# A change to a kernel

A Trainium2 kernel in raw Bass for eight cores. Each change is traced through the code before it is run; then its result is given, and at the end why.

## The inputs

From the reference program:

~~~python
kernel_name = 'mk_prb_d1_jaxref_2048_850e49'
def setup_inputs(seed: int = 0):
    np.random.seed(seed)
    _w = jnp.asarray
    def _L0_attn_setup():
        import jax, jax.numpy as jnp
        import numpy as np
        EMBED_DIM = 2048
        NUM_HEADS = 16
        HEAD_DIM = EMBED_DIM // NUM_HEADS
        KV_C = 512
        Q_C = 1536
        B, S = (2, 2048)
        SCALE = 1.0 / np.sqrt(HEAD_DIM)
        key = jax.random.key(seed)
        ks = jax.random.split(key, 6)
        init = lambda k, shape: jax.random.normal(k, shape, dtype=jnp.float32) / np.sqrt(shape[1])
        return {'x': jax.random.normal(ks[0], (B, S, EMBED_DIM), dtype=jnp.float32), 'w_dq': init(ks[1], (Q_C, EMBED_DIM)), 'w_uq': init(ks[2], (NUM_HEADS * HEAD_DIM, Q_C)), 'w_dkv': init(ks[3], (KV_C, EMBED_DIM)), 'w_ukv': init(ks[4], (2 * NUM_HEADS * HEAD_DIM, KV_C)), 'w_out': init(ks[5], (EMBED_DIM, EMBED_DIM))}
    _L0_attn_in = _L0_attn_setup()
    def _L0_ffn_setup():
        import jax, jax.numpy as jnp
        import numpy as np
        EPS = 1e-05
        def _weight_quant(w):
            scale = jnp.clip(jnp.mean(jnp.abs(w)), EPS, None)
            wq = jnp.clip(jnp.round(w / scale), -1.0, 1.0) * scale
            return w + jax.lax.stop_gradient(wq - w)
        def _act_quant(x):
            scale = 127.0 / jnp.clip(jnp.max(jnp.abs(x), axis=-1, keepdims=True), EPS, None)
            xq = jnp.clip(jnp.round(x * scale), -128.0, 127.0) / scale
            return x + jax.lax.stop_gradient(xq - x)
        def _bitlinear(x, w):
            return jnp.einsum('...i,oi->...o', _act_quant(x), _weight_quant(w))
        key = jax.random.key(seed)
        k1, k2, k3, k4 = jax.random.split(key, 4)
        d_model, d_ffn = (2048, 8192)
        B, S = (4, 2048)
        x = jax.random.normal(k1, (B, S, d_model), dtype=jnp.float32)
        w_gate = jax.random.normal(k2, (d_ffn, d_model), dtype=jnp.float32) * d_model ** (-0.5)
        w_up = jax.random.normal(k3, (d_ffn, d_model), dtype=jnp.float32) * d_model ** (-0.5)
        w_down = jax.random.normal(k4, (d_model, d_ffn), dtype=jnp.float32) * d_ffn ** (-0.5)
        return {'x': x, 'w_gate': w_gate, 'w_up': w_up, 'w_down': w_down}
    _L0_ffn_in = _L0_ffn_setup()
    _d = {
        "L0_attn_x": _L0_attn_in["x"],
        "L0_attn_w_dq": _L0_attn_in["w_dq"],
        "L0_attn_w_uq": _L0_attn_in["w_uq"],
        "L0_attn_w_dkv": _L0_attn_in["w_dkv"],
        "L0_attn_w_ukv": _L0_attn_in["w_ukv"],
        "L0_attn_w_out": _L0_attn_in["w_out"],
        "L0_ffn_w_gate": _L0_ffn_in["w_gate"],
        "L0_ffn_w_up": _L0_ffn_in["w_up"],
        "L0_ffn_w_down": _L0_ffn_in["w_down"],
    }
    _x0 = _d["L0_attn_x"]
    _d["L0_attn_x"] = jax.random.normal(jax.random.fold_in(jax.random.key(seed), 1), (2, 4096, 2048), dtype=_x0.dtype)
    del _x0
    return _d
~~~

## The kernel

This version passes the check below. Parts that the changes do not touch are left out, as marked.

~~~python
import math
import contextlib
import numpy as np
import ml_dtypes
import concourse.bass as bass
import concourse.mybir as mybir
from concourse.bass_utils import run_bass_kernel_spmd
F32 = mybir.dt.float32
BF16 = mybir.dt.bfloat16
F16 = mybir.dt.float16
I32 = mybir.dt.int32
I16 = mybir.dt.int16
AF = mybir.ActivationFunctionType
ALU = mybir.AluOpType
AX = mybir.AxisListType.X
NCORES = 8
D = 2048
FD = 16
QCD = 12
KVCD = 4
HN = 16
FF = 8192
FH = FF // 128
NK = 4096
NKC = 32
NT = 36
NQ = 1024
NQT = 8
SCALE = 1.0 / math.sqrt(128.0)
F16B = 1536.0
EPS = 1e-5
EXPB = -5.0
MASKED = -30000.0
KB = 1024
SB0 = 16512
NW = float(D) * FF
SWEEP = [(k // 4, k, k % 4, None) for k in (0, 4, 1, 5, 2, 6, 3, 7)]
SWEEP += [(1, k, 0, None) for k in (0, 1, 2, 3) + tuple(range(8, 20))]
SWEEP += [(None, k, 0, (k - 20) // 4) for k in range(20, NKC)]
assert len(SWEEP) == NT
def items_of(h):
    fl = [f for j in range(8) for f in (("k", h + 1, j), ("v", h + 1, j))] if h + 1 < HN else []
    return fl[:3] + [("o", h - 1, 0)] + fl[3:] if h >= 1 else fl
FIRST_ITEMS = [f for j in range(8) for f in (("k", 0, j), ("v", 0, j))]
ALL_ITEMS = FIRST_ITEMS + [f for h in range(HN) for f in items_of(h)] + [("o", HN - 1, 0)]
ITEM_NO = {f: i + 1 for i, f in enumerate(ALL_ITEMS)}
NITEM = len(ALL_ITEMS)
LAST_FILL = ITEM_NO["v", HN - 1, 7]
NU, NV, NS = 12, 80, 42
NG = 3 * FH - NU - NV - NS
V_FIRST, S_FIRST, G_FIRST = NU, NU + NV, NU + NV + NS
V_RING, S_RING = 4, 2
V_AFTER = (1, 2, 4, 5, 7, 8, 10, 11, 13, 14, 15)
S_AFTER = (3, 8, 14, 19, 25, 31)
XR = 6
FILL_AT = {1 + k * 35 // 30: (2 + k // 2, 2 * (k % 2)) for k in range(30)}
H_SLOT = [(p + 2) % 4 if p < 22 else p % 2 for p in range(FH // 2 - 2)]
H_USE = [1 + H_SLOT[:p].count(s) for p, s in enumerate(H_SLOT)]
H_PREV = [max([q for q in range(p) if H_SLOT[q] == s], default=None) for p, s in enumerate(H_SLOT)]
def h_place(n):
    return (n + 4) % FH
def build_nc():
    nc = bass.Bass("TRN2", target_bir_lowering=False)
    xk_d = nc.dram_tensor("xk", [NK, D], F32, kind="ExternalInput").ap()
    wdq_d = nc.dram_tensor("wdqt", [QCD, 128, D], F32, kind="ExternalInput").ap()
    wuq_d = nc.dram_tensor("wuqt", [FD, 128, 1536], F32, kind="ExternalInput").ap()
    wdkv_d = nc.dram_tensor("wdkvt", [KVCD, 128, D], F32, kind="ExternalInput").ap()
    wukv_d = nc.dram_tensor("wukvp", [4, 128, 2 * D], F32, kind="ExternalInput").ap()
    wo_d = nc.dram_tensor("wot", [FD, 128, D], F32, kind="ExternalInput").ap()
    wg_d = nc.dram_tensor("wgt", [FH, 128, D], F32, kind="ExternalInput").ap()
    wu_d = nc.dram_tensor("wut", [FH, 128, D], F32, kind="ExternalInput").ap()
    wd_d = nc.dram_tensor("wdt", [FH, 128, D], F32, kind="ExternalInput").ap()
    xot_d = nc.dram_tensor("xot", [FD, 128, NQ], F32, kind="ExternalInput").ap()
    masks_d = nc.dram_tensor("masks", [128, 128], BF16, kind="ExternalInput").ap()
    ident_d = nc.dram_tensor("identc", [128, 128], BF16, kind="ExternalInput").ap()
    cid_d = nc.dram_tensor("cidc", [1, 8], I32, kind="ExternalInput").ap()
    y_d = nc.dram_tensor("y", [D, NQ], F32, kind="ExternalOutput").ap()
    hs_d = nc.dram_tensor("hs", [FH // 2, 128, 2 * NQ], F32).ap()
    aos_d = nc.dram_tensor("aos", [FD, 128, NQ], BF16).ap()
    xqs_d = nc.dram_tensor("xqs", [NQT, 128, D], F16).ap()
    def at(name, shape, dt, kb):
        return nc.alloc_sbuf_tensor_at(name, shape, dt, offset=SB0 + int(kb * KB))
    identb = at("identb", [128, 128], BF16, 0)
    masksb = at("masksb", [128, 128], BF16, 206)
    qcur = tuple(at("qcur%d" % i, [128, NQ], BF16, 0.5 + 2 * i) for i in range(2))
    small = {}
    off = 4.5 * KB
    for name, shape, dt in (
            ("mv", [128, NKC, 2], F32), ("lnv", [128, NKC], F32), ("rstd", [128, NKC], F32),
            ("nbias", [128, NKC], F32), ("bst", [128, 2, 4, 6], F32), ("scq", [128, 8], F32),
            ("xnmax", [128, 8], F32), ("acc3", [128, 4], F32), ("thr", [128, 16], F32),
            ("sgs", [128, 8], F32),
            ("hlow", [128, 8], F32), ("vec", [128, 4, 8], F32), ("identf", [128, 128], F32), ("auxs", [128, 16], F32),
            ("cpool", [128, 4], F32), ("rcp", [128, 8], F32), ("onesf", [128, 128], F32), ("cids", [1, 16], I32)):
        small[name] = nc.alloc_sbuf_tensor_at(name, shape, dt, offset=SB0 + int(off))
        off += 4 * math.prod(shape[1:])
        off = (off + 31) // 32 * 32
    assert off <= 8 * KB, off
    mv, lnv, rstd, nbias, bst = (small["mv"], small["lnv"], small["rstd"], small["nbias"], small["bst"])
    scq, xnmax, acc3, thr = small["scq"], small["xnmax"], small["acc3"], small["thr"]
    sgs, hlow = small["sgs"], small["hlow"]
    vec, identf, auxs, cpool = small["vec"], small["identf"], small["auxs"], small["cpool"]
# ... lines 103 to 125 left out
    kg = at("kg", [128, 2, NK], BF16, 140)
    vg = at("vg", [128, 2, NKC, 130], BF16, 175.5)
    ptile = at("ptile", [128, 4, 512], BF16, 194)
    onrm = at("onrm", [128, 8, 128], BF16, 198)
    xqfm = at("xqfm", [128, NQT, FD, 128], F16, 108)
    tsum = at("tsum", [128, 3, 4, 8, 128], F16, 8)
    gst = at("gst", [128, 2, D], F32, 40)
# ... lines 133 to 161 left out
    pp = tuple(nc.alloc_psum_tensor("pp%d" % i, [128, 1024], F32) for i in range(4))
# ... lines 163 to 166 left out
    def sem(name):
        return stack.enter_context(nc.semaphore(name))
    c_id, c_in, c_set = sem("c_id"), sem("c_in"), sem("c_set")
    x_in = tuple(sem("x_in%d" % i) for i in range(XR))
    wk_in, wr_in = tuple(sem("wk_in%d" % i) for i in range(4)), tuple(sem("wr_in%d" % i) for i in range(5))
    wu_c = tuple(sem("wu_c%d" % i) for i in range(4))
# ... lines 173 to 206 left out
    def acc_col(k, half=0):
        return accTw[:, k // 64, 2 * (k % 64) + half:2 * (k % 64) + half + 1]
    def heads_out(bank_no):
        return pp[bank_no // 2].ap()[:, 512 * (bank_no % 2):512 * (bank_no % 2) + 387].rearrange(
            "p (b c) -> p b c", c=129)
    sums_out = (heads_out(0), heads_out(2)[:, 0:2, :], heads_out(1))
    onrm_out = (onrm[:, 0:3, :], onrm.ap().rearrange("p (a b) c -> p a b c", b=4)[:, :, 3, :], onrm[:, 4:7, :])
    def hq(n):
        n = h_place(n)
        part, first = (0, 0) if n < 34 else (1, 34) if n < 50 else (2, 50)
        return hqs[part][:, n - first, :]
    def gate_w(n, k):
        return tw[:, n % 2, 0, 8 * k:8 * k + 8, :]
    def up_w(n, k):
        return tw[:, n % 2, 1, 8 * k:8 * k + 8, :]
    def own(half, k):
        return xqfm[:, 4 * half:4 * half + 4, 8 * k:8 * k + 8, :]
    def hqint(n):
        n = h_place(n)
        part, first = (0, 0) if n < 34 else (1, 34) if n < 50 else (2, 50)
        return hqi[part][:, n - first, :]
    def sync_prog(e):
        e.dma_start(out=identb[:], in_=ident_d).then_inc(c_id, 16)
        for it in range(XR):
            e.dma_start(out=xrs[it][:], in_=xk_d[it * 128:(it + 1) * 128, :]).then_inc(x_in[it], 16)
        e.dma_start(out=masksb[:], in_=masks_d).then_inc(c_in, 16)
        e.dma_start(out=cids[0:1, 0:8], in_=cid_d).then_inc(c_in, 16)
        for it in range(XR, NKC):
            e.wait_ge(xn_s, it - XR + 1)
            e.dma_start(out=xrs[it % XR][:], in_=xk_d[it * 128:(it + 1) * 128, :]).then_inc(x_in[it % XR], 16)
        def load_own(it):
            if it < 2:
                e.wait_ge(xn_s, NKC - 5 + it)
            else:
                e.wait_ge(xqn_s, it - 1)
            e.dma_start(out=xo[:, it % 2, :], in_=xk_d[it * 128:(it + 1) * 128, :]).then_inc(xo_ld[it % 2], 16)
        def store_own(it):
            e.wait_ge(xt_v, 2 * (it + 1))
            e.dma_start(out=xqs_d[it], in_=xqf[:, it % 2, :, :].rearrange("p f c -> p (f c)")
                        ).then_inc(xqs_o[it % 2], 16)
        def load_sum(u):
            if u == 0:
                e.wait_ge(xn_s, NKC)
            elif u == 1:
                e.wait_ge(dkv_mm, NKC)
            elif u >= 3:
                e.wait_ge(p_u, u - 2)
            e.dma_start(out=usum[u % 3][:], in_=scale_blocks[u]).then_inc(p_in[u % 3], 16)
        load_own(0)
        load_own(1)
        for u in range(3):
            load_sum(u)
        load_own(2)
        load_own(3)
        load_sum(3)
        for it in range(4, NQT):
            load_own(it)
            store_own(it - 4)
            load_sum(it)
        for it in range(4, NQT):
            store_own(it)
            load_sum(it + 4)
        e.wait_ge(qp_mm, 2 * QCD)
        for b in range(NV):
            if b >= V_RING:
                e.wait_ge(p_v, 2 * (b - V_RING + 1))
            e.dma_start(out=svr[:, b % V_RING, :], in_=scale_blocks[V_FIRST + b]).then_inc(v_in[b % V_RING], 16)
        e.wait_ge(p_v, 2 * NV)
        e.wait_ge(xqs_o[0], 64)
        e.wait_ge(xqs_o[1], 64)
        e.dma_start(out=xqfm.ap().rearrange("p t f c -> p t (f c)"), in_=xqs_d.rearrange("t p c -> p t c")
                    ).then_inc(xqf_in, 16)
        e.wait_ge(kv_ev, LAST_FILL)
        for n in range(FH):
            if n in (2, 3):
                e.wait_ge(t0_v, 2 * n - 3)
            elif n >= 4:
                e.wait_ge(gt_s, n - 3)
            e.dma_start(out=gst[:, n % 2, :], in_=wg_d[n]).then_inc(gw_in[n % 2], 16)
            if n in (2, 3):
                e.wait_ge(t0_v, 2 * n - 2)
            elif n >= 4:
                e.wait_ge(ut_s, n - 3)
            e.dma_start(out=ust[:, n % 2, :], in_=wu_d[n]).then_inc(uw_in[n % 2], 16)
        def load_h(p):
            if p == 0:
                e.wait_ge(hs_o[0], 16 * 15)
                e.wait_ge(hs_o[1], 16 * 15)
                e.wait_ge(h_v, FH)
            elif p == 1:
                e.wait_ge(hx_t, 1)
                e.wait_ge(hm_v, FH)
            elif p in (2, 3):
                e.wait_ge(hq_v, 2 * (p - 1))
            else:
                e.wait_ge(hq_v, 2 * H_PREV[p] + 6)
            e.dma_start(out=hpair[H_SLOT[p]].ap().rearrange("p a c -> p (a c)"), in_=hs_d[p]
                        ).then_inc(hb_in[H_SLOT[p]], 16)
        def load_wd(m):
            if m == 0:
                e.wait_ge(m3, FH)
            if m >= 2:
                e.wait_ge(dt_s, m - 1)
            e.dma_start(out=dst[:, m % 2, :], in_=wd_d[m]).then_inc(d_in[m % 2], 16)
        for p in range(9):
            load_h(p)
        load_wd(0)
        load_wd(1)
        for p in range(9, 16):
            load_h(p)
        for b in range(16):
            if b < 14:
                load_h(16 + b)
            load_wd(b + 2)
        def load_y(oc):
            if oc == 0:
                e.wait_ge(d1_mm, 16)
                e.wait_ge(hq_v, FH)
                e.wait_ge(ao_o[0], 128)
                e.wait_ge(ao_o[1], 128)
            if oc >= 2:
                e.wait_ge(y_v, oc - 1)
            e.dma_start(out=xos[:, oc % 2, :], in_=xot_d[oc]).then_inc(xo_in[oc % 2], 16)
            e.dma_start(out=aoi[:, oc % 2, :], in_=aos_d[oc]).then_inc(ao_in[oc % 2], 16)
        load_wd(18)
        load_wd(19)
        load_y(0)
        load_y(1)
        load_wd(20)
        load_wd(21)
        load_y(2)
        load_y(3)
        for oc in range(4, FD):
            for m in range(22 + 4 * (oc - 4), min(26 + 4 * (oc - 4), FH)):
                load_wd(m)
            load_y(oc)
        e.wait_ge(y_v, FD + 1)
        e.dma_start(out=y_d[128 * (FD - 1):128 * FD, 512:1024], in_=hst[:, 3, 512:1024]).then_inc(y_l, 16)
        for s in range(4):
            e.wait_ge(y_o[s], 64)
        e.wait_ge(y_l, 16)
    def pool_prog(e):
        for cc in range(KVCD):
            e.wait_ge(x_in[cc], 16)
            e.dma_start(out=wdkv[:, cc, :, :].rearrange("p f c -> p (f c)"), in_=wdkv_d[cc]).then_inc(wk_in[cc], 16)
        def load_query_weight(n):
            if n < 5:
                e.wait_ge(xn_s, 20 + 2 * n)
            else:
                e.wait_ge(qp_mm, 2 * (n - 4))
            if n < QCD:
                e.dma_start(out=wring[n % 5][:], in_=wdq_d[n]).then_inc(wr_in[n % 5], 16)
            else:
                e.dma_start(out=wring[n % 5][:, 0:1536], in_=wuq_d[n - QCD]).then_inc(wr_in[n % 5], 16)
        def load_kv_weight(p):
            e.dma_start(out=wukv[:, p, :, :, :].rearrange("p u g c -> p (u g c)"), in_=wukv_d[p]).then_inc(wu_c[p], 16)
        for n in range(QCD + FD):
            load_query_weight(n)
            if n == 10:
                e.wait_ge(xn_s, NKC)
                load_kv_weight(0)
        e.wait_ge(qp_mm, 2 * (QCD + FD))
        e.wait_ge(p_u, NU)
        e.wait_ge(xqn_s, NQT)
        for b in range(NS):
            if b >= S_RING:
                e.wait_ge(p_s, 2 * (b - S_RING + 1))
            e.dma_start(out=ssr[:, b % S_RING, :], in_=scale_blocks[S_FIRST + b]).then_inc(s_in[b % S_RING], 16)
            if b in (2, 4, 6):
                load_kv_weight(b // 2)
        e.wait_ge(pv_mm, NT * HN)
        for j in range(2):
            e.dma_start(out=sgb[:, j, :], in_=scale_blocks[G_FIRST + j]).then_inc(pg_in[j], 16)
        for n in range(1, FH + 1):
            if n + 1 < NG:
                e.wait_ge(p_g, n)
                e.dma_start(out=sgb[:, (n + 1) % 2, :], in_=scale_blocks[G_FIRST + n + 1]).then_inc(pg_in[(n + 1) % 2], 16)
            if n == NG + 2:
                e.wait_ge(p_g, NG)
                for oc in range(4):
                    e.dma_start(out=wob[:, oc, :, :].rearrange("p f c -> p (f c)"), in_=wo_d[oc]).then_inc(wo_in[oc], 16)
            e.wait_ge(h_v, n)
            if n % 2 == 0 and n <= FH - 4:
                s = (n // 2 - 1) % 2
                e.dma_start(out=hs_d[n // 2 - 1], in_=hst[:, 2 * s:2 * s + 2, :].rearrange("p a c -> p (a c)")
                            ).then_inc(hs_o[s], 16)
        e.wait_ge(hm_v, FH)
        for oc in range(4, 6):
            e.dma_start(out=wob[:, oc, :, :].rearrange("p f c -> p (f c)"), in_=wo_d[oc]).then_inc(wo_in[oc], 16)
        for oc in range(FD):
            e.wait_ge(ao_v, oc + 1)
            e.dma_start(out=aos_d[oc], in_=aob[:, oc % 2, :]).then_inc(ao_o[oc % 2], 16)
            if oc + 6 < FD:
                e.dma_start(out=wob[:, oc % 6, :, :].rearrange("p f c -> p (f c)"), in_=wo_d[oc + 6]
                            ).then_inc(wo_in[oc % 6], 16)
        for oc in range(FD - 1):
            e.wait_ge(y_v, oc + 1)
            e.dma_start(out=y_d[oc * 128:(oc + 1) * 128, :], in_=hst[:, oc % 4, :]).then_inc(y_o[oc % 4], 16)
        e.wait_ge(y_v, FD)
        e.dma_start(out=y_d[128 * (FD - 1):128 * FD, 0:512], in_=hst[:, 3, 0:512]).then_inc(y_o[3], 16)
        for s in range(4):
            e.wait_ge(y_o[s], 64)
        e.wait_ge(y_l, 16)
    def act_prog(e):
        def dkv_evac(d):
            gi, cc = divmod(d, KVCD)
            e.wait_ge(dkv_mm, d + 1)
            e.activation(out=ckv[:, cc, gi * 512:(gi + 1) * 512], in_=banks[cc], func=AF.Identity).then_inc(dkv_s, 1)
        def abs_full(k, buf, ready, n, done):
            e.wait_ge(ready, n)
            e.activation(out=buf, in_=buf, func=AF.Abs, accum_out=acc_col(k)).then_inc(done, 1)
        e.wait_ge(c_set, 5)
        e.activation(out=auxs[:, 15:16], in_=cpool[:, 0:1], func=AF.Exp)
        for i in range(NKC + 1):
            if i < NKC:
                e.wait_ge(bn_v, i + 1)
                e.activation(out=lnv[:, i:i + 1], in_=mv[:, i, 1:2], func=AF.Ln, bias=EPS).then_inc(ll_s, 1)
                e.wait_ge(ll_s, i + 1)
                e.activation(out=rstd[:, i:i + 1], in_=lnv[:, i:i + 1], func=AF.Exp, scale=-0.5).then_inc(ls_s, 1)
            if i < 3 or i >= 4:
                j = i if i < 3 else i - 1
                e.wait_ge(nb_v, j + 1)
                if j >= 3:
                    e.wait_ge(tp_mm, 2 * (j - 2))
                e.activation(out=xntb[:, j % 3, :], in_=xrs[j % XR][:], func=AF.Identity, scale=rstd[:, j:j + 1],
                             bias=nbias[:, j:j + 1]).then_inc(xn_s, 1)
                if j >= 5:
                    dkv_evac(j - 5)
        for d in range(NKC - 5, NKC):
            dkv_evac(d)
        for it in range(NQT):
            c = slice(it, it + 1)
            e.wait_ge(xo_ld[it % 2], 16 * (it // 2 + 1))
            if it >= 1:
                e.wait_ge(xqr_s, it)
            e.activation(out=xnq[:], in_=xo[:, it % 2, :], func=AF.Identity, scale=rstd[:, c], bias=nbias[:, c]
                         ).then_inc(xqn_s, 1)
            e.wait_ge(xq_sc, it + 1)
            if it >= 1:
                e.wait_ge(xq_v, it)
            e.activation(out=xqi[:], in_=xnq[:], func=AF.Identity, scale=scq[:, c]).then_inc(xqr_s, 1)
            if it >= 1:
                abs_full(it - 1, usum[(it - 1) % 3][:], p_in[(it - 1) % 3], 16 * ((it - 1) // 3 + 1), p_u)
        for u in range(NQT - 1, NU):
            abs_full(u, usum[u % 3][:], p_in[u % 3], 16 * (u // 3 + 1), p_u)
        def abs_half(i):
            b, half = divmod(i, 2)
            e.wait_ge(s_in[b % S_RING], 16 * (b // S_RING + 1))
            buf = ssr[:, b % S_RING, 1024 * half:1024 * half + 1024]
            e.activation(out=buf, in_=buf, func=AF.Abs, accum_out=acc_col(S_FIRST + b, half)).then_inc(p_s, 1)
        pk = 0
        for h in range(HN):
            for t in range(NT):
                n = NT * h + t
                q0 = 128 * SWEEP[t][2]
                e.wait_ge(sc_mm, n + 1)
                if n >= 4:
                    e.wait_ge(pv_mm, n - 3)
                e.activation(out=ptile[:, n % 4, q0:512], in_=banks[3 + n % 3][:, q0:512], func=AF.Exp, scale=SCALE,
                             bias=EXPB).then_inc(ex_s, 1)
                if t in S_AFTER and pk < 2 * NS:
                    abs_half(pk)
                    pk += 1
        assert pk == 2 * NS
        e.wait_ge(pv_mm, NT * HN)
        def h_abs(n):
            e.wait_ge(h_v, n + 1)
            e.activation(out=gs[:, n % 2, :], in_=hst[:, n % 4, :], func=AF.Abs).then_inc(ha_s, 1)
        for st in range(FH + 1):
            if st >= 2:
                h_abs(st - 2)
            if st < FH:
                e.wait_ge(m1, st + 1)
                if st >= 2:
                    e.wait_ge(c11_v, st - 1)
                e.activation(out=p1s[:, st % 2, :], in_=banks[6 + st % 2], func=AF.Identity).then_inc(s1_s, 1)
                e.wait_ge(m7, st + 1)
                if st >= 1:
                    e.wait_ge(c22_v, st)
                e.activation(out=p7s[:], in_=banks[4 + st % 2], func=AF.Identity).then_inc(s7_s, 1)
            if 1 <= st < NG + 1:
                n = st - 1
                abs_full(G_FIRST + n, sgb[:, n % 2, :], pg_in[n % 2], 16 * (n // 2 + 1), p_g)
            if st >= 1:
                n = st - 1
                e.wait_ge(gs_v, 2 * n + 2)
                e.activation(out=gs[:, n % 2, :], in_=gs[:, n % 2, :], func=AF.Silu).then_inc(si_s, 1)
            if st < FH:
                e.wait_ge(m6, st + 1)
                if st >= 1:
# ... lines 497 to 504 left out
                             ).then_inc(gt_s, 1)
                e.wait_ge(uw_in[n % 2], 16 * (n // 2 + 1))
                e.wait_ge(m4, n - 1)
                e.wait_ge(ws1_v, n - 1)
                e.activation(out=twi[:, n % 2, 1, :], in_=ust[:, n % 2, :], func=AF.Identity, scale=thr[:, 1:2]
                             ).then_inc(ut_s, 1)
        h_abs(FH - 1)
        def hq_float(s):
            n = (s - 4) % FH
            e.wait_ge(hq_v, s + 1)
            e.activation(out=hq(n), in_=hqint(n), func=AF.Identity).then_inc(hq_s, 1)
        def tern_wd(m, out):
            e.wait_ge(d_in[m % 2], 16 * (m // 2 + 1))
            e.wait_ge(sd_v, 4)
            e.activation(out=out, in_=dst[:, m % 2, :], func=AF.Identity, scale=thr[:, 2:3]).then_inc(dt_s, 1)
        for s in range(36):
            hq_float(s)
            if s in (29, 31):
                tern_wd((s - 29) // 2, td1i[:, (s - 29) // 2, :])
        for b in range(16):
            if b >= 2:
                e.wait_ge(d1_mm, b - 1)
                tern_wd(b, td1i[:, b % 2, :])
            if b < 14:
                hq_float(36 + 2 * b)
                hq_float(37 + 2 * b)
        e.wait_ge(op_mm, 2 * FD)
        for m in range(16, FH):
            if m >= 22:
                e.wait_ge(d2_mm, m - 21)
            tern_wd(m, td2i[:, (m - 16) % 6, :])
    def dve_prog(e):
        e.wait_ge(c_id, 16)
        e.memset(cpool[:, 0:1], EPS).then_inc(c_set, 1)
        e.memset(cpool[:, 1:2], EXPB).then_inc(c_set, 1)
        e.memset(onesf[:], 1.0).then_inc(c_set, 1)
        e.tensor_copy(out=identf[:], in_=identb[:]).then_inc(c_set, 1)
        e.memset(accTw[:], 0.0).then_inc(c_set, 1)
        for i in range(NKC + 3):
            if i < NKC:
                e.wait_ge(x_in[i % XR], 16 * (i // XR + 1))
                for c in range(4):
                    b = e.bn_stats(out=bst[:, i % 2, c, :], in_=xrs[i % XR][:, 512 * c:512 * c + 512])
                b.then_inc(bq_v, 1)
                e.wait_ge(bq_v, i + 1)
                e.bn_aggr(out=mv[:, i, :], in_=bst[:, i % 2, :, :].rearrange("p c s -> p (c s)")).then_inc(bn_v, 1)
            if i < 3 or 4 <= i <= NKC:
                j = i if i < 3 else i - 1
                e.wait_ge(ls_s, j + 1)
                e.scalar_tensor_tensor(out=nbias[:, j:j + 1], in0=mv[:, j, 0:1], scalar=-1.0, in1=rstd[:, j:j + 1],
                                       op0=ALU.mult, op1=ALU.mult).then_inc(nb_v, 1)
            if i >= 3:
                j = i - 3
                gi, sl = divmod(j, 4)
                if gi >= 4 and sl == 0:
                    e.wait_ge(dkv_mm, 4 * (gi - 1))
                for half in range(2):
                    e.wait_ge(tp_mm, 2 * j + half + 1)
                    cols = slice(512 * (gi % 2) + 128 * sl, 512 * (gi % 2) + 128 * sl + 128)
                    dst_x = xnofm[:, 8 * half:8 * half + 8, cols] if gi < 2 else \
                        xnf[:, gi % 2, 8 * half:8 * half + 8, 128 * sl:128 * sl + 128]
                    e.tensor_copy(out=dst_x, in_=tbanks[2 * (j % 2) + half].rearrange("p (f c) -> p f c", c=128)
                                  ).then_inc(tp_v, 1)
        def own_scale(it):
            c = slice(it, it + 1)
            e.wait_ge(xqn_s, it + 1)
            e.reduce_max(out=xnmax[:, c], in_=xnq[:], axis=AX, apply_absolute_value=True).then_inc(xqm_v, 1)
            e.wait_ge(xqm_v, 3 * it + 1)
            e.tensor_scalar(out=xnmax[:, c], in0=xnmax[:, c], scalar1=EPS, scalar2=None, op0=ALU.max).then_inc(xqm_v, 1)
            e.wait_ge(xqm_v, 3 * it + 2)
            e.tensor_scalar(out=scq[:, c], in0=xnmax[:, c], scalar1=1.0 / 127.0, scalar2=None,
                            op0=ALU.mult).then_inc(xqm_v, 1)
            e.wait_ge(xqm_v, 3 * it + 3)
            e.reciprocal(out=scq[:, c], in_=scq[:, c]).then_inc(xq_sc, 1)
        def own_round(it):
            e.wait_ge(xqr_s, it + 1)
            if it >= 1:
                e.wait_ge(xt_mm, 2 * it)
            e.tensor_copy(out=xqt[:], in_=xqi[:]).then_inc(xq_v, 1)
        def own_evac(it):
            if it >= 2:
                e.wait_ge(xqs_o[it % 2], 16 * (it // 2))
            for half in range(2):
                e.wait_ge(xt_mm, 2 * it + half + 1)
                e.tensor_copy(out=xqf[:, it % 2, 8 * half:8 * half + 8, :],
                              in_=tbanks[2 * (it % 2) + half].rearrange("p (f c) -> p f c", c=128)).then_inc(xt_v, 1)
        def q_evac(n, half):
            e.wait_ge(qp_mm, 2 * n + half + 1)
            dst_q = qcfm[:, n, half * 512:(half + 1) * 512] if n < QCD else \
                qfm[:, n - QCD, half * 512:(half + 1) * 512]
            e.tensor_copy(out=dst_q, in_=banks[(2 * n + half) % 4]).then_inc(qp_ev, 1)
        for n in range(QCD):
            if 1 <= n < NQT + 1:
                own_scale(n - 1)
            q_evac(n, 0)
            if 1 <= n < NQT + 1:
                own_round(n - 1)
            q_evac(n, 1)
            if 3 <= n < NQT + 3:
                own_evac(n - 3)
        for n in range(QCD, QCD + FD):
            q_evac(n, 0)
            q_evac(n, 1)
        def abs_half(i):
            b, half = divmod(i, 2)
            e.wait_ge(v_in[b % V_RING], 16 * (b // V_RING + 1))
            e.reduce_sum(out=acc_col(V_FIRST + b, half), in_=svr[:, b % V_RING, 1024 * half:1024 * half + 1024],
                         axis=AX, apply_absolute_value=True).then_inc(p_v, 1)
        def item_evac(f, bank_no):
            kind, i, j = f
            e.wait_ge(kv_mm, ITEM_NO[f])
            if kind == "k":
                e.tensor_copy(out=kg[:, i % 2, j * 512:(j + 1) * 512], in_=banks[bank_no]).then_inc(kv_ev, 1)
            elif kind == "v":
                e.tensor_copy(out=vg[:, i % 2, 4 * j:4 * j + 4, 0:128],
                              in_=banks[bank_no].rearrange("p (j c) -> p j c", c=128)).then_inc(kv_ev, 1)
            else:
                e.tensor_copy(out=otall[:, i, :], in_=obank if bank_no == 3 else tbanks[bank_no - 4]
                              ).then_inc(kv_ev, 1)
        def q_copy(h):
            if h >= 2:
                e.wait_ge(sc_mm, NT * (h - 1))
            e.tensor_copy(out=qcur[h % 2][:], in_=qfm[:, h, :]).then_inc(qc_v, 1)
        def normalise(h):
            e.wait_ge(pv_mm, NT * (h + 1))
            if h >= 1:
                e.wait_ge(kv_mm, ITEM_NO["o", h - 1, 0])
                e.wait_ge(nr_v, 3 * h)
            cols = (rcp[:, 0:3], rcp[:, 3:5], rcp[:, 5:8])
            for g in range(3):
                e.reciprocal(out=cols[g].unsqueeze(2), in_=sums_out[g][:, :, 128:129]).then_inc(rc_v, 1)
            for g in range(3):
                e.wait_ge(rc_v, 3 * h + g + 1)
                e.tensor_tensor(out=onrm_out[g], in0=sums_out[g][:, :, 0:128],
                                in1=cols[g].unsqueeze(2).to_broadcast([128, 2 if g == 1 else 3, 128]), op=ALU.mult
                                ).then_inc(nr_v, 1)
        def tern_first(n, gu):
            e.wait_ge((gw_in, uw_in)[gu][n], 16)
            e.tensor_scalar(out=twi[:, n, gu, :], in0=(gst, ust)[gu][:, n, :], scalar1=thr[:, gu:gu + 1],
                            scalar2=None, op0=ALU.mult).then_inc(t0_v, 1)
            e.wait_ge(t0_v, 2 * n + gu + 1)
            e.tensor_scalar(out=tw[:, n, gu, :, :].rearrange("p f c -> p (f c)"), in0=twi[:, n, gu, :],
                            scalar1=-1.0, scalar2=1.0, op0=ALU.max, op1=ALU.min).then_inc((tg_v, tu_v)[gu], 1)
        def clip_gate(n):
            e.wait_ge(gt_s, n - 1)
            e.tensor_scalar(out=tw[:, n % 2, 0, :, :].rearrange("p f c -> p (f c)"), in0=twi[:, n % 2, 0, :],
                            scalar1=-1.0, scalar2=1.0, op0=ALU.max, op1=ALU.min).then_inc(tg_v, 1)
        def clip_up(n):
            e.wait_ge(ut_s, n - 1)
            e.tensor_scalar(out=tw[:, n % 2, 1, :, :].rearrange("p f c -> p (f c)"), in0=twi[:, n % 2, 1, :],
                            scalar1=-1.0, scalar2=1.0, op0=ALU.max, op1=ALU.min).then_inc(tu_v, 1)
        def s3_sum(n):
            e.wait_ge(tg_v, n + 1)
            e.wait_ge(tu_v, n + 1)
            if n >= 1:
                e.wait_ge(m7, n)
            e.tensor_tensor(out=ws[:, 2, :, :], in0=gate_w(n, 0), in1=up_w(n, 0), op=ALU.subtract).then_inc(ws3_v, 1)
        def s2_sum(n):
            e.wait_ge(ws3_v, n + 1)
            if n >= 1:
                e.wait_ge(m6, n)
                e.wait_ge(ws4_v, n)
            e.tensor_tensor(out=ws[:, 1, :, :], in0=up_w(n, 1), in1=ws[:, 2, :, :], op=ALU.subtract).then_inc(ws2_v, 1)
        def s1_sum(n):
            if n >= 1:
                e.wait_ge(m5, n)
            e.tensor_tensor(out=ws[:, 0, :, :], in0=up_w(n, 0), in1=up_w(n, 1), op=ALU.add).then_inc(ws1_v, 1)
        def s4_sum(n):
            e.wait_ge(ws2_v, n + 1)
            if n >= 1:
                e.wait_ge(m3, n)
            e.tensor_tensor(out=ws[:, 3, :, :], in0=gate_w(n, 1), in1=ws[:, 1, :, :], op=ALU.subtract).then_inc(ws4_v, 1)
        def gate_first(n):
            e.wait_ge(m2, n + 1)
            e.wait_ge(s1_s, n + 1)
            if n >= 2:
                e.wait_ge(hm_v, n - 1)
            e.tensor_tensor(out=gs[:, n % 2, 0:512], in0=banks[n % 2], in1=p1s[:, n % 2, :], op=ALU.add
                            ).then_inc(c11_v, 1)
        def gate_scale(n, half):
            if half == 0:
                e.wait_ge(c11_v, n + 1)
                e.tensor_tensor(out=gs[:, n % 2, 0:512], in0=gs[:, n % 2, 0:512], in1=sgrow[:, 0:512], op=ALU.mult
                                ).then_inc(gs_v, 1)
            else:
                e.wait_ge(m3, n + 1)
                e.tensor_tensor(out=gs[:, n % 2, 512:1024], in0=banks[6 + n % 2], in1=sgrow[:, 512:1024], op=ALU.mult
                                ).then_inc(gs_v, 1)
        def up_second(n):
            e.wait_ge(m5, n + 1)
            e.wait_ge(s7_s, n + 1)
            if n >= 4:
                e.wait_ge(hs_o[n // 2 % 2], 16 * (n // 4))
                e.wait_ge(ha_s, n - 3)
            e.tensor_tensor(out=hst[:, n % 4, 512:1024], in0=banks[6 + n % 2], in1=p7s[:], op=ALU.add
                            ).then_inc(c22_v, 1)
        def up_first(n):
            e.wait_ge(m4, n + 1)
            e.wait_ge(sq_s, n + 1)
            e.tensor_tensor(out=hst[:, n % 4, 0:512], in0=banks[4 + n % 2], in1=qsn[:], op=ALU.add
                            ).then_inc(c21_v, 1)
        def hidden(n):
            e.wait_ge(si_s, n + 1)
            e.wait_ge(c21_v, n + 1)
            e.wait_ge(c22_v, n + 1)
            e.tensor_tensor(out=hst[:, n % 4, :], in0=hst[:, n % 4, :], in1=gs[:, n % 2, :], op=ALU.mult
                            ).then_inc(h_v, 1)
        def largest(n):
            e.wait_ge(ha_s, n + 1)
            if n == 0:
                e.tensor_copy(out=hmx[:], in_=gs[:, 0, :]).then_inc(hm_v, 1)
            else:
                e.wait_ge(hm_v, n)
                e.tensor_tensor(out=hmx[:], in0=gs[:, n % 2, :], in1=hmx[:], op=ALU.max).then_inc(hm_v, 1)
# ... lines 719 to 735 left out
        def weight_scales():
            e.wait_ge(p_u, NU)
            e.wait_ge(p_v, 2 * NV)
            e.wait_ge(p_s, 2 * NS)
            for mi in range(2):
                e.reduce_sum(out=acc3[:, mi:mi + 1], in_=accTw[:, mi, :], axis=AX).then_inc(sc_v, 1)
            e.wait_ge(sc_t, 1)
            e.tensor_copy(out=auxs[0:1, 4:6], in_=banks[7][0:1, 0:2]).then_inc(sc_v, 1)
# ... lines 744 to 768 left out
        e.wait_ge(xqs_o[1], 64)
        e.wait_ge(p_u, NU)
        e.memset(vg.ap().rearrange("p a j c -> p (a j) c")[:, :, 128:129], 1.0).then_inc(vo_v, 1)
        q_copy(0)
# ... lines 773 to 775 left out
        for h in range(HN):
            if h >= 1:
                normalise(h - 1)
            for i, f in enumerate(items_of(h)):
                item_evac(f, 6 + ITEM_NO[f] % 2)
                if i == 4:
                    q_copy(h + 1)
                if i in V_AFTER and pk < 2 * NV:
                    abs_half(pk)
                    pk += 1
# ... lines 786 to 828 left out
        def ao_evac(oc):
            e.wait_ge(op_mm, 2 * oc + 2)
            if oc >= 2:
                e.wait_ge(ao_o[oc % 2], 16 * (oc // 2))
            e.tensor_copy(out=aob[:, oc % 2, :], in_=pp[(oc + 1) % 2][:]).then_inc(ao_v, 1)
        def hq_round(s):
            n = (s - 4) % FH
            p, half = divmod(n, 2)
            if s >= 4:
                e.wait_ge(hb_in[H_SLOT[p]], 16 * H_USE[p])
            src = hst[:, s, :] if s < 4 else hpair[H_SLOT[p]][:, half, :]
            if s == 34:
                e.wait_ge(op_mm, 2 * FD)
            if s == 62:
                e.wait_ge(ao_o[0], 128)
                e.wait_ge(ao_o[1], 128)
            e.tensor_tensor(out=hqint(n), in0=src, in1=qrow[:], op=ALU.mult).then_inc(hq_v, 1)
        def clip_wd(m, out, src):
            e.wait_ge(dt_s, m + 1)
            e.tensor_scalar(out=out, in0=src, scalar1=-1.0, scalar2=1.0, op0=ALU.max, op1=ALU.min).then_inc(dq_v, 1)
        def clip1(b):
            clip_wd(b, td1[:, b % 2, :, :, :].rearrange("p f o c -> p (f o c)"), td1i[:, b % 2, :])
        def clip2(m):
            sl = (m - 16) % 6
            clip_wd(m, td2[:, sl, :, :].rearrange("p f c -> p (f c)"), td2i[:, sl, :])
# ... lines 854 to 903 left out
        def y_pre(oc):
            e.wait_ge(xo_in[oc % 2], 16 * (oc // 2 + 1))
            e.wait_ge(ao_in[oc % 2], 16 * (oc // 2 + 1))
            e.tensor_tensor(out=xos[:, oc % 2, :], in0=xos[:, oc % 2, :], in1=aoi[:, oc % 2, :], op=ALU.add
                            ).then_inc(yx_v, 1)
        def y_scale(oc):
            if oc < 4:
                e.wait_ge(d1_mm, 16)
                e.wait_ge(hq_v, FH)
            else:
                e.wait_ge(d2_mm, 4 * (oc - 3))
                e.wait_ge(y_o[oc % 4], 16 * (oc // 4))
            e.tensor_tensor(out=hst[:, oc % 4, :], in0=pp[oc % 4][:], in1=drow[:], op=ALU.mult).then_inc(ym_v, 1)
        def y_add(oc):
            e.wait_ge(ym_v, oc + 1)
            e.wait_ge(yx_v, oc + 1)
            e.tensor_tensor(out=hst[:, oc % 4, :], in0=hst[:, oc % 4, :], in1=xos[:, oc % 2, :], op=ALU.add
                            ).then_inc(y_v, 1)
        def y_last(half):
            c = slice(512 * half, 512 * half + 512)
            e.wait_ge(d2_mm, 4 * (FD - 5) + half + 1)
            if half == 0:
                e.wait_ge(y_o[3], 48)
                e.wait_ge(yx_v, FD)
            e.tensor_tensor(out=hst[:, 3, c], in0=pp[3][:, c], in1=drow[:, c], op=ALU.mult).then_inc(ym_v, 1)
            e.wait_ge(ym_v, FD + half)
            e.tensor_tensor(out=hst[:, 3, c], in0=hst[:, 3, c], in1=xos[:, 1, c], op=ALU.add).then_inc(y_v, 1)
# ... lines 931 to 955 left out
    def pe_prog(e):
        e.wait_ge(c_id, 16)
        for i in range(NKC + 4):
            if i < NKC:
                e.wait_ge(xn_s, i + 1)
                for half in range(2):
                    if i >= 2:
                        e.wait_ge(tp_v, 2 * (i - 2) + half + 1)
                    for f in range(8):
                        fc = 8 * half + f
                        mm = e.transpose(out=tbanks[2 * (i % 2) + half][:, f * 128:(f + 1) * 128],
                                         in_=xntb[:, i % 3, fc * 128:(fc + 1) * 128], identity=identb[:])
                    mm.then_inc(tp_mm, 1)
            if i >= 4:
                gi, cc = divmod(i - 4, KVCD)
                if cc == 0:
                    e.wait_ge(tp_v, 8 * (gi + 1))
                if gi >= 1:
                    e.wait_ge(dkv_s, 4 * (gi - 1) + cc + 1)
                for fc in range(FD):
                    if gi == 0 and fc == 0:
                        e.wait_ge(wk_in[cc], 16)
                    rhs = xnofm[:, fc, 512 * gi:512 * gi + 512] if gi < 2 else xnf[:, gi % 2, fc, :]
                    mm = e.matmul(out=banks[cc], lhsT=wdkv[:, cc, fc, :], rhs=rhs,
                                  start=(fc == 0), stop=(fc == FD - 1))
                mm.then_inc(dkv_mm, 1)
        def own_transpose(it):
            e.wait_ge(xq_v, it + 1)
            for half in range(2):
                if it >= 2:
                    e.wait_ge(xt_v, 2 * (it - 2) + half + 1)
                for f in range(8):
                    fc = 8 * half + f
                    mm = e.transpose(out=tbanks[2 * (it % 2) + half][:, f * 128:(f + 1) * 128],
                                     in_=xqt[:, fc * 128:(fc + 1) * 128], identity=identb[:])
                mm.then_inc(xt_mm, 1)
        e.wait_ge(tp_v, 2 * NKC)
        for n in range(QCD + FD):
            e.wait_ge(wr_in[n % 5], 16 * (n // 5 + 1))
            nch = FD if n < QCD else QCD
            if n == QCD:
                e.wait_ge(qp_ev, 2 * QCD)
            for half in range(2):
                i = 2 * n + half
                if i >= 4:
                    e.wait_ge(qp_ev, i - 3)
                else:
                    e.wait_ge(dkv_s, NKC - 3 + i)
                src = xnofm if n < QCD else qcfm
                for fc in range(nch):
                    mm = e.matmul(out=banks[i % 4], lhsT=wring[n % 5][:, fc * 128:(fc + 1) * 128],
                                  rhs=src[:, fc, half * 512:(half + 1) * 512],
                                  start=(fc == 0), stop=(fc == nch - 1))
                mm.then_inc(qp_mm, 1)
            if 2 <= n < NQT + 2:
                own_transpose(n - 2)
        e.wait_ge(xt_v, 2 * NQT)
        e.wait_ge(c_in, 32)
        qsel, zsel = [], []
        for i in range(3):
            r = e.alloc_register("qsel%d" % i)
            e.reg_load(r, cids[0:1, i:i + 1])
            qsel.append(e.snap(r, donate=True, min_val=0, max_val=512))
            r = e.alloc_register("zsel%d" % i)
            e.reg_load(r, cids[0:1, 3 + i:4 + i])
            zsel.append(e.snap(r, donate=True, min_val=0, max_val=129))
        e.wait_ge(qp_ev, 2 * (QCD + FD))
        def fill_mm(f, bank_no, lo, hi):
            kind, i, j = f
            if kind == "o":
                if lo == 0:
                    e.wait_ge(nr_v, 3 * (i + 1))
                out = obank if bank_no == 3 else tbanks[bank_no - 4]
                for u in range(2 * lo, 2 * hi):
                    mm = e.transpose(out=out[:, 128 * u:128 * u + 128], in_=onrm[:, u, :], identity=identb[:])
            else:
                bank = banks[bank_no]
                cols = slice(128 * (i % 4), 128 * (i % 4) + 128)
                if i % 4 == 0 and j == 0 and kind == "k" and lo == 0:
                    e.wait_ge(wu_c[i // 4], 16)
                for u in range(lo, hi):
                    if kind == "k":
                        mm = e.matmul(out=bank, lhsT=wukv[:, i // 4, u, 0, cols],
                                      rhs=ckv[:, u, j * 512:(j + 1) * 512], start=(u == 0), stop=(u == 3))
                    else:
                        for cc in range(KVCD):
                            mm = e.matmul(out=bank[:, 128 * u:128 * u + 128],
                                          lhsT=ckv[:, cc, (4 * j + u) * 128:(4 * j + u + 1) * 128],
                                          rhs=wukv[:, i // 4, cc, 1, cols],
                                          start=(cc == 0), stop=(cc == 3))
            if hi == 4:
                mm.then_inc(kv_mm, 1)
        for i, f in enumerate(FIRST_ITEMS):
            if i >= 4:
                e.wait_ge(kv_ev, i - 3)
            fill_mm(f, 4 + i % 4, 0, 4)
        def score(n):
            h, t = divmod(n, NT)
            half, key, b0, slot = SWEEP[t]
            if n >= 3:
                e.wait_ge(ex_s, n - 2)
            e.wait_ge(kv_ev, len(FIRST_ITEMS) if h == 0 else ITEM_NO["k", h, key // 4])
# ... lines 1058 to 1070 left out
        def out_block(half, slot, b):
            if slot is None:
                return sums_out[1][:, half, :] if b == 3 else sums_out[2 * half][:, b, :]
            if b < 3:
                return pp[0].ap()[:, 129 * b:129 * b + 513 + 128][:, bass.ds(qsel[slot], 129)]
            return pp[1].ap()[:, 0:258][:, bass.ds(zsel[slot], 129)]
        def weigh(n):
            h, t = divmod(n, NT)
            half, key, b0, slot = SWEEP[t]
            e.wait_ge(ex_s, n + 1)
            if h >= 1 and t < 2:
                e.wait_ge(nr_v, 3 * (h - 1) + 2 + t)
            if h >= 1:
# ... lines 1084 to 1086 left out
            for b in range(b0, 4):
                mm = e.matmul(out=out_block(half, slot, b), lhsT=ptile[:, n % 4, 128 * b:128 * b + 128],
                              rhs=vg[:, h % 2, key, 0:129], start=(t == 0 and b in (0, 3)) or (t == 1 and b == 0),
                              stop=(t == NT - 1), skip_group_check=True)
            mm.then_inc(pv_mm, 1)
# ... lines 1092 to 1131 left out
        def product(bank_no, weights, tokens, start, done):
            for fc in range(8):
                mm = e.matmul(out=banks[bank_no], lhsT=weights[:, fc, :], rhs=tokens[:, :, fc, :],
                              start=(start and fc == 0), stop=(fc == 7), skip_group_check=True)
            mm.then_inc(done, 1)
        def prod1(n):
            e.wait_ge(tg_v, n + 1)
            if n >= 2:
                e.wait_ge(gs_v, 2 * n - 2)
            product(6 + n % 2, gate_w(n, 0), own(0, 0), True, m1)
        def prod7(n):
            e.wait_ge(ws3_v, n + 1)
            if n >= 2:
                e.wait_ge(c21_v, n - 1)
            product(4 + n % 2, ws[:, 2, :, :], own(1, 0), True, m7)
        def prod3(n):
            e.wait_ge(ws4_v, n + 1)
            e.wait_ge(c22_v, n + 1)
            product(6 + n % 2, ws[:, 3, :, :], own(1, 1), False, m3)
        def prod6(n):
            e.wait_ge(ws2_v, n + 1)
            e.wait_ge(s1_s, n + 1)
            product(6 + n % 2, ws[:, 1, :, :], tsum[:, 1, :, :, :], False, m6)
        def prod2(n):
            if n >= 2:
                e.wait_ge(c11_v, n - 1)
            product(n % 2, gate_w(n, 1), own(0, 1), True, m2)
        def prod4(n):
            e.wait_ge(tu_v, n + 1)
            e.wait_ge(s7_s, n + 1)
            product(4 + n % 2, up_w(n, 1), tsum[:, 2, :, :, :], False, m4)
        def prod5(n):
            e.wait_ge(ws1_v, n + 1)
            e.wait_ge(sq_s, n + 1)
            product(6 + n % 2, ws[:, 0, :, :], tsum[:, 0, :, :, :], False, m5)
# ... lines 1167 to 1181 left out
        def out_half(oc, half):
            for ic in range(FD):
                mm = e.matmul(out=banks[2 * ((oc + 1) % 2) + half], lhsT=wob[:, oc % 6, ic, :],
                              rhs=otall[:, ic, half * 512:(half + 1) * 512],
                              start=(ic == 0), stop=(ic == FD - 1))
            mm.then_inc(op_mm, 1)
        def out_proj(oc):
            e.wait_ge(wo_in[oc % 6], 16 * (oc // 6 + 1))
            if oc >= 2:
                e.wait_ge(ao_v, oc - 1)
            out_half(oc, 0)
            out_half(oc, 1)
# ... lines 1194 to 1247 left out
        for half in range(2):
            for hc in range(FH):
                m = FH - 4 + hc // 16
                if half == 0 and hc % 16 == 0:
                    e.wait_ge(dq_v, m + 1)
                mm = e.matmul(out=banks[6 + half], lhsT=td2[:, (m - 16) % 6, hc % 16, :],
# ... lines 1254 to 1257 left out
        def _(e):
            sync_prog(nc.sync)
        @block.vector
        def _(e):
            dve_prog(nc.vector)
        @block.scalar
        def _(e):
            act_prog(nc.scalar)
        @block.tensor
        def _(e):
            pe_prog(nc.tensor)
        @block.gpsimd
        def _(e):
            pool_prog(nc.gpsimd)
    stack.close()
    return nc
_BF = ml_dtypes.bfloat16
def halves_of(c):
    return (c // 4, c % 4), (c // 4, 7 - c % 4)
def _consts():
    masks = np.where(np.arange(128)[None, :] >= np.arange(128)[:, None], 0.0, MASKED).astype(_BF)
    ident = np.eye(128, dtype=np.float32).astype(_BF)
    return masks, ident
# ... lines 1281 to 1285 left out
    def out_major(w, rows):
        t = np.asarray(w, np.float32).reshape(rows // 128, 128, -1, 128)
        return np.ascontiguousarray(t.transpose(0, 3, 2, 1)).reshape(rows // 128, 128, -1)
# ... lines 1289 to 1320 left out
~~~

## The check

Each version is built for the chip and then run in the instruction-level simulator with its race detector on. The run must end, and the outputs must be finite and agree with the reference within bounds. A version can fail by a data race, a semaphore race, a deadlock, NaN or inf, wrong values, a read of memory that it has not written, or a refusal by the build. The simulator fills memory that was never written with NaN and refuses most reads of bytes that still belong to an earlier tile.

## Change 1, to the kernel above

~~~diff
--- before.py
+++ after.py
@@ -53,6 +53,8 @@
 V_AFTER = (1, 2, 4, 5, 7, 8, 10, 11, 13, 14, 15)
 S_AFTER = (3, 8, 14, 19, 25, 31)
 XR = 6
+LAG = 7
+OWN_AT = [1 + 3 * it // 2 for it in range(8)]
 FILL_AT = {1 + k * 35 // 30: (2 + k // 2, 2 * (k % 2)) for k in range(30)}
 H_SLOT = [(p + 2) % 4 if p < 22 else p % 2 for p in range(FH // 2 - 2)]
 H_USE = [1 + H_SLOT[:p].count(s) for p, s in enumerate(H_SLOT)]
@@ -258,14 +260,14 @@
             load_sum(u)
         load_own(2)
         load_own(3)
-        load_sum(3)
         for it in range(4, NQT):
             load_own(it)
             store_own(it - 4)
-            load_sum(it)
         for it in range(4, NQT):
+            load_sum(it - 1)
             store_own(it)
-            load_sum(it + 4)
+        for u in range(7, NU):
+            load_sum(u)
         e.wait_ge(qp_mm, 2 * QCD)
         for b in range(NV):
             if b >= V_RING:
@@ -347,7 +349,8 @@
         e.wait_ge(y_l, 16)
     def pool_prog(e):
         for cc in range(KVCD):
-            e.wait_ge(x_in[cc], 16)
+            if cc == 0:
+                e.wait_ge(x_in[3], 16)
             e.dma_start(out=wdkv[:, cc, :, :].rearrange("p f c -> p (f c)"), in_=wdkv_d[cc]).then_inc(wk_in[cc], 16)
         def load_query_weight(n):
             if n < 5:
@@ -372,8 +375,8 @@
             if b >= S_RING:
                 e.wait_ge(p_s, 2 * (b - S_RING + 1))
             e.dma_start(out=ssr[:, b % S_RING, :], in_=scale_blocks[S_FIRST + b]).then_inc(s_in[b % S_RING], 16)
-            if b in (2, 4, 6):
-                load_kv_weight(b // 2)
+            if b in (4, 14, 24):
+                load_kv_weight(1 + b // 10)
         e.wait_ge(pv_mm, NT * HN)
         for j in range(2):
             e.dma_start(out=sgb[:, j, :], in_=scale_blocks[G_FIRST + j]).then_inc(pg_in[j], 16)
@@ -423,8 +426,8 @@
                 e.activation(out=lnv[:, i:i + 1], in_=mv[:, i, 1:2], func=AF.Ln, bias=EPS).then_inc(ll_s, 1)
                 e.wait_ge(ll_s, i + 1)
                 e.activation(out=rstd[:, i:i + 1], in_=lnv[:, i:i + 1], func=AF.Exp, scale=-0.5).then_inc(ls_s, 1)
-            if i < 3 or i >= 4:
-                j = i if i < 3 else i - 1
+            if i != LAG:
+                j = i if i < LAG else i - 1
                 e.wait_ge(nb_v, j + 1)
                 if j >= 3:
                     e.wait_ge(tp_mm, 2 * (j - 2))
@@ -445,9 +448,9 @@
             if it >= 1:
                 e.wait_ge(xq_v, it)
             e.activation(out=xqi[:], in_=xnq[:], func=AF.Identity, scale=scq[:, c]).then_inc(xqr_s, 1)
-            if it >= 1:
+            if 1 <= it < 4:
                 abs_full(it - 1, usum[(it - 1) % 3][:], p_in[(it - 1) % 3], 16 * ((it - 1) // 3 + 1), p_u)
-        for u in range(NQT - 1, NU):
+        for u in range(3, NU):
             abs_full(u, usum[u % 3][:], p_in[u % 3], 16 * (u // 3 + 1), p_u)
         def abs_half(i):
             b, half = divmod(i, 2)
@@ -548,8 +551,8 @@
                 b.then_inc(bq_v, 1)
                 e.wait_ge(bq_v, i + 1)
                 e.bn_aggr(out=mv[:, i, :], in_=bst[:, i % 2, :, :].rearrange("p c s -> p (c s)")).then_inc(bn_v, 1)
-            if i < 3 or 4 <= i <= NKC:
-                j = i if i < 3 else i - 1
+            if i != LAG and i <= NKC:
+                j = i if i < LAG else i - 1
                 e.wait_ge(ls_s, j + 1)
                 e.scalar_tensor_tensor(out=nbias[:, j:j + 1], in0=mv[:, j, 0:1], scalar=-1.0, in1=rstd[:, j:j + 1],
                                        op0=ALU.mult, op1=ALU.mult).then_inc(nb_v, 1)
@@ -594,17 +597,19 @@
                 qfm[:, n - QCD, half * 512:(half + 1) * 512]
             e.tensor_copy(out=dst_q, in_=banks[(2 * n + half) % 4]).then_inc(qp_ev, 1)
         for n in range(QCD):
-            if 1 <= n < NQT + 1:
-                own_scale(n - 1)
+            if n in OWN_AT:
+                own_scale(OWN_AT.index(n))
             q_evac(n, 0)
-            if 1 <= n < NQT + 1:
-                own_round(n - 1)
+            if n in OWN_AT:
+                own_round(OWN_AT.index(n))
             q_evac(n, 1)
-            if 3 <= n < NQT + 3:
-                own_evac(n - 3)
+            if n - 2 in OWN_AT:
+                own_evac(OWN_AT.index(n - 2))
         for n in range(QCD, QCD + FD):
             q_evac(n, 0)
             q_evac(n, 1)
+            if n - 2 in OWN_AT:
+                own_evac(OWN_AT.index(n - 2))
         def abs_half(i):
             b, half = divmod(i, 2)
             e.wait_ge(v_in[b % V_RING], 16 * (b // V_RING + 1))
@@ -1007,8 +1012,8 @@
                                   rhs=src[:, fc, half * 512:(half + 1) * 512],
                                   start=(fc == 0), stop=(fc == nch - 1))
                 mm.then_inc(qp_mm, 1)
-            if 2 <= n < NQT + 2:
-                own_transpose(n - 2)
+            if n - 1 in OWN_AT:
+                own_transpose(OWN_AT.index(n - 1))
         e.wait_ge(xt_v, 2 * NQT)
         e.wait_ge(c_in, 32)
         qsel, zsel = [], []
~~~

### Trace

1. The diff in order.
 - Constants: `LAG = 7`, and `OWN_AT`, which evaluates to [1, 2, 4, 5, 7, 8, 10, 11].
 - sync_prog: the order of `load_sum` (usum slots, `p_in`, `p_u`) against `load_own` and `store_own`.
 - pool_prog: the `wdkv` loads wait once on `x_in[3]`; the `wukv` parts go after b = 4, 14, 24.
 - act_prog: the skipped trip moves from 3 to `LAG` (`nb_v`, `xn_s`, `dkv_mm`); the sums interleaved with own tiles become 0..2.
 - dve_prog: the `nbias` skip moves to `LAG` (`ls_s`, `nb_v`); own work follows `OWN_AT`.
 - pe_prog: `own_transpose` follows `OWN_AT`.

2. sync_prog. `load_sum` is called for u = 0, 1, 2, then 3, 4, 5, 6 (`it - 1` for it = 4..7), then 7..11: twelve calls, each once, equal to `NU`. Slot reuse waits `p_u >= u - 2`; u = 3 needs `p_u` 1, which ACT gives at own trip it = 1. Can `load_own(4)` stall ACT's sums? It waits `xqn_s` 3, given at ACT trip it = 2. ACT's sums at trips 1, 2 and 3 need only loads 0..2, issued before it. Unit 3 comes after all ACT own trips; `load_sum(3)` follows `store_own(3)`, which needs `xt_v` 8. The cycle question therefore passes to the own schedule in step 4.

3. pool_prog. The `wdkv` tiles have not been loaded earlier in this program, and four loads use four semaphores `wk_in[cc]`. `x_in[3]` reaches 16 from the fourth x load with no dependence on ACT, so this wait ends. The kv parts are `1 + b // 10`: b = 4 gives 1, 14 gives 2, 24 gives 3. Issue of block 24 needs `p_s >= 46`. `S_AFTER` gives 6 halves a head, so count 46 falls in head 7. Part 3 is first needed by head 12's fills, made during head 11. Part 2 (`p_s` 26, head 4) is needed during head 7; part 1 (`p_s` 6, head 0) during head 3. All arrive earlier in the dependency order, and the PE waits on `wu_c`. These close.

4. Own tiles on DVE and PE. `own_round(it)` runs at DVE n = `OWN_AT[it]`, the transpose at PE n + 1, the evacuation at DVE n + 2.
 - First: `own_round(0)` at n = 1, transpose at PE n = 2, evacuation at n = 3. `own_round(1)` at DVE n = 2 waits `xt_mm` 2. PE n = 2 gives it after matmuls i = 4 and 5, which need `qp_ev` 1 and 2, from DVE n = 0. No cycle.
 - Middle: `own_round(4)` at n = 7 waits `xt_mm` 8, from transpose 3 at PE n = 6, which needs `xq_v` 4 (DVE n = 5) and `xt_v` 3 and 4 (evacuation 1 at DVE n = 4).
 - Last: round 7 at n = 11, transpose at PE n = 12, evacuation at DVE n = 13, which the added lines in the second loop cover; evacuation 6 is at n = 12.
 All eight are evacuated, so `xt_v` reaches 16. Step 2's question closes here, provided the program reaches this phase.

5. The normalisation loop on ACT, first trips. For i = 0 ACT does Ln, Exp (`ls_s` 1), then waits `nb_v` 1. DVE trip 0 does `bn_aggr`, then waits `ls_s` 1 and writes nbias. That alternates without a cycle. At i = 3 ACT now runs j = 3 and waits `tp_mm` 2, which is PE's transpose of tile 0, needing `xn_s` 1 only. For i = 4, j = 4, ACT waits `tp_mm` 4: tile 1, also free.

6. ACT trip i = 5. Since 5 < 7, `j = i` = 5. The normalise activation gives `xn_s` 6. Then `if j >= 5: dkv_evac(j - 5)` calls `dkv_evac(0)`, whose first instruction is `e.wait_ge(dkv_mm, d + 1)`, so ACT waits `dkv_mm >= 1` before it begins trip 6. Who gives the first `dkv_mm`?

7. PE trip 4 gives it. There it first transposes tile 4, waiting `tp_v` 5 and 6 (tile 2, DVE trip 5). Then gi, cc = 0, 0, and `if cc == 0: e.wait_ge(tp_v, 8 * (gi + 1))` asks for `tp_v >= 8`. Each tile gives two counts, so tiles 0..3 must all be copied out. DVE copies tile `j = i - 3`, so tile 3 is copied in DVE trip i = 6.

8. DVE trip 6, in order. It does bn_stats and bn_aggr for tile 6. The x slot is `xrs[0]`, whose reload waits `xn_s` 1, so the data arrives. Next `if i != LAG and i <= NKC` holds, j = 6, and `e.wait_ge(ls_s, j + 1)` needs `ls_s >= 7`. The copies of tile 3 stand after that wait in DVE's program. The seventh `ls_s` is the rstd Exp of ACT trip 6, which stands after `dkv_evac(0)` of ACT trip 5.

9. The ring is closed: ACT trip 5 waits `dkv_mm` 1; PE trip 4 waits `tp_v` 8; DVE trip 6 waits `ls_s` 7; ACT trip 6 would give it. Can anything else raise one of these? In the printed code `ls_s` has one producer, `tp_v` only the DVE loop and `dkv_mm` only the PE loop. All three loops are fully printed here. At the stop `ls_s` is 6, `tp_v` 6 and `dkv_mm` 0. Each engine's waits stand in its own instruction stream, and the Trainium skill's architecture page says the streams have their own program counters and meet only through semaphores, so no later instruction of a stream runs past its wait.

10. The earlier version, to test the reading. With the skip at 3, j = 5 falls in ACT trip 6, after that trip's `ls_s` 7. DVE trip 6 has j = 5 and asks only `ls_s` 6. The ring was open by that one trip; moving the skip to 7 places it after the first `dkv_evac`, and removes the slack exactly where it is used.

11. Could a race come before the stop? `xntb[j % 3]` is rewritten after `tp_mm >= 2 * (j - 2)`: tile 3 overwrites tile 0 after count 2, which marks both transposes of tile 0. For `xrs`, a reload of slot 0 waits `xn_s` 1, after ACT's read; DVE's bn_stats read of it precedes that through `bn_v`, `ls_s` and `nb_v`. The `tbanks` for tile 2 wait `tp_v` 1 and 2. The constant-column `nbias` and `rstd` writes are distinct. Nothing is unordered before the stop.

12. Weighing. The left-out parts (score, weigh, scale_step, own_sums and others) lie after this phase or do not produce these three semaphores. The other edits close as traced. The fault that is met first, on every schedule, is the three-engine wait ring at tile 6 of the first phase. The forecast is a deadlock.

Verdict before the run: it deadlocks (chance of passing: 2 in 100).

### Result

The version deadlocked.

~~~text
DeadlockException: Deadlock detected!
simulate(): machine quiescent with 5 timeline(s) still parked — deadlock:
  Core 0: ACT waits for PE, PE waits for DVE, DVE waits for ACT.
  Core 0: ACT is stuck at I-5796 (EventSemaphore, just before kernel.py:417): dkv_mm (Sem130) is 0 and must be >= 1. PE I-9933 (Matmult, kernel.py:984) would add 1, but comes 17 instructions after I-9916, where PE is stuck; 31 more instructions would add to it.
  Core 0: PE is stuck at I-9916 (EventSemaphore, just before kernel.py:984): tp_v (Sem129) is 6 and must be >= 8. DVE I-1003 (TensorCopy, kernel.py:569) would add 1, but comes 3 instructions after I-1000, where DVE is stuck; 57 more instructions would add to it.
  Core 0: DVE is stuck at I-1000 (EventSemaphore, just before kernel.py:557): ls_s (Sem125) is 6 and must be >= 7. ACT I-5801 (Activation, kernel.py:428) would add 1, but comes 5 instructions after I-5796, where ACT is stuck; 25 more instructions would add to it.
  Core 0: SP is stuck at I-163 (EventSemaphore, just before kernel.py:238): xn_s (Sem127) is 6 and must be >= 7. ACT I-5804 (Activation, kernel.py:434) would add 1, but comes 8 instructions after I-5796, where ACT is stuck; 25 more instructions would add to it.
  Core 0: PL is stuck at I-27916 (EventSemaphore, just before kernel.py:361): xn_s (Sem127) is 6 and must be >= 20. ACT I-5804 (Activation, kernel.py:434) would add 1, but comes 8 instructions after I-5796, where ACT is stuck; 25 more instructions would add to it.
~~~

## Trying a fix

Steps 6 to 9 found it: ACT's I-5796 waits for `dkv_mm` 1, PE's I-9916 for `tp_v` 8 and DVE's I-1000 for `ls_s` 7. `dkv_evac(0)` must return to ACT trip 6, behind `ls_s` 7. Counting evacuations by `i` does this and leaves `LAG` at 7.

~~~diff
--- before.py
+++ after.py
@@ -434,6 +434,6 @@
                 e.activation(out=xntb[:, j % 3, :], in_=xrs[j % XR][:], func=AF.Identity, scale=rstd[:, j:j + 1],
                              bias=nbias[:, j:j + 1]).then_inc(xn_s, 1)
-                if j >= 5:
-                    dkv_evac(j - 5)
+            if i >= 6:
+                dkv_evac(i - 6)
         for d in range(NKC - 5, NKC):
             dkv_evac(d)
~~~

ACT gives `ls_s` 7 before it waits for `dkv_mm` 1, so DVE trip 6 copies tile 3 and PE goes on. Trip 7 skips the normalisation but still runs `dkv_evac(1)`, which needs PE trip 5 and tiles already normalised. Trips 6 to 32 make evacuations 0 to 26, and the loop behind makes 27 to 31, so all 32 occur once. The shifted own tiles close by count; left-out buffer placements that may overlap them are the remaining risk. Chance of passing: 88 in 100.

The patched version passed the check.

The pass confirms that the ring is open and that no fault of the change hid behind it in the check; the patched version was not run on a chip. The patch cures the fault and gives up no part of the change: `LAG` stays 7, and evacuation 0 stays in trip 6, as before the change. "must return to ACT trip 6" is too strong: trip 7 also stands behind `ls_s` 7. No other printed place needs mending.

## Why change 1 failed

A wait may stand in a stream only where the count it asks for does not depend on something later in the same stream. Each engine has its own stream, and the streams synchronise only through semaphores, as the Trainium skill's architecture page says. Before the change, the skip at trip 3 kept the first evacuation one trip behind its index. A chip would hang too (not run); the skill lists unsatisfiable semaphore waits as a cause of hangs.

The trace in hindsight. The forecast was right. Steps 6 to 9 decide it, and the values at the end of step 9 are the message's own. Step 10 gives the right reason why the earlier kernel was safe.

Step 12's claim about the left-out parts rests on unseen lines, though the message's named producers agree with it. The stop settles only the ring in the first phase. Steps 2 to 4, on the sums, the `wukv` parts and the own tiles, are borne out by the pass of the patched version, which leaves those edits in place.

To carry over. When a skipped trip in a loop shared by several engines moves, recheck each wait that is tied to the shifted index: list, for each trip whose index shifts (here trips 3 to 7), what each engine must already have signalled before it parks.
